# A change to a kernel

A Trainium2 kernel in raw Bass. Each change is traced through the code before it is run; then its result is given, and at the end why.

## The inputs

From the reference program:

~~~python
kernel_name = 'mk_vit_tower_postln_d4_tok_img256_r4_822c09'
~~~

The reference program's inputs, by name, type and shape:

~~~text
x: float32 [16, 3, 96, 96]
L0_tok_W: float32 [64, 768]
L0_tok_b: float32 [64]
L0_attn_ln_w: float32 [64]
L0_attn_ln_b: float32 [64]
L0_attn_Wu: float32 [64, 128]
L0_attn_bu: float32 [128]
L0_attn_Wv: float32 [64, 128]
L0_attn_bv: float32 [128]
L0_attn_Wbase: float32 [64, 128]
L0_attn_bbase: float32 [128]
L0_attn_q_w: float32 [1, 128]
L0_attn_q_b: float32 [1, 128]
L0_attn_k_w: float32 [1, 128]
L0_attn_k_b: float32 [1, 128]
L0_attn_w_rel: float32 [2047]
L0_attn_Wo: float32 [128, 64]
L0_attn_bo: float32 [64]
L0_ffn_gate_w: float32 [64, 8]
L0_ffn_gate_b: float32 [8]
L0_ffn_w1: float32 [8, 64, 256]
L0_ffn_b1: float32 [8, 256]
L0_ffn_w2: float32 [8, 256, 64]
L0_ffn_b2: float32 [8, 64]
L1_attn_nu_log: float32 [64]
L1_attn_theta_log: float32 [64]
L1_attn_gamma_log: float32 [64]
L1_attn_B_re: float32 [64, 64]
L1_attn_B_im: float32 [64, 64]
L1_attn_C_re: float32 [64, 64]
L1_attn_C_im: float32 [64, 64]
L1_ffn_router_w: float32 [8, 64]
L1_ffn_w1: float32 [8, 64, 64]
L1_ffn_b1: float32 [8, 64]
L1_ffn_w2: float32 [8, 64, 64]
L1_ffn_b2: float32 [8, 64]
L2_attn_Wq: float32 [64, 64]
L2_attn_Wk: float32 [64, 64]
L2_attn_Wv: float32 [64, 64]
L2_attn_Wo: float32 [64, 64]
L2_ffn_gamma: float32 [64]
L2_ffn_beta: float32 [64]
L2_ffn_Wr: float32 [64, 8]
L2_ffn_br: float32 [8]
L2_ffn_W1: float32 [8, 64, 128]
L2_ffn_b1: float32 [8, 128]
L2_ffn_W2: float32 [8, 128, 64]
L2_ffn_b2: float32 [8, 64]
L3_attn_W: float32 [64, 64]
L3_ffn_W1: float32 [64, 256]
L3_ffn_b1: float32 [256]
L3_ffn_Wg: float32 [256, 8]
L3_ffn_bg: float32 [8]
L3_ffn_Wd: float32 [8, 256, 64]
L3_ffn_bd: float32 [8, 64]
~~~

## The kernel

This version passes the check below. Parts that the changes do not touch are left out, as marked.

~~~python
from contextlib import ExitStack
import numpy as np
import concourse.bass as bass
from concourse import mybir
ALU = mybir.AluOpType
ACT = mybir.ActivationFunctionType
AX = mybir.AxisListType.X
F32 = mybir.dt.float32
BF16 = mybir.dt.bfloat16
I16, I32 = mybir.dt.int16, mybir.dt.int32
P = 128
IMAGES, SIDE, PATCH, CHANNELS = 16, 96, 16, 3
POS = (SIDE // PATCH) ** 2
TOK = IMAGES * POS
D = 64
HALF = TOK // 2
TT, NT = 96, HALF // 96
PER = IMAGES // 2
IN_K = CHANNELS * PATCH * PATCH // P
E = 8
CAP = -(-5 * TOK // (4 * E))
MPE = 1024
HEADS, DH, TOP = 4, 16, 8
SPAD = 40
QT = 5
LAST, HALF_KEYS = QT - 1, POS // 2
SCORE_UNITS = [(j, g) for j in (0, 1) for g in range(j + 1)] + [(LAST, s) for s in range(3)] \
    + [(j, g) for j in (2, 3) for g in range(j + 1)]
FT = 5
NEG = -1.0e30
EPS = 1e-5
FMAX = 3.4028234e38
PI = float(np.pi)
WIDTHS = [
# ... lines 35 to 48 left out
OFF = {}
# ... lines 50 to 53 left out
WCOLS = _at
GROUPS = {"tok": ("tok_w", "gamma_log"), "a0": ("bu", "bo_row"), "f0": ("gate_w", "w1_0"), "f0b": ("w2_0", "w2_0"),
          "cen": ("lru_c1", "b2_2"), "r1": ("lru_b1", "w1_1"), "r2": ("wq2", "w1_2"), "r3": ("W3", "Wd")}
CONST_WIDTHS = [("ident", P), ("ident2", P), ("centre", P), ("mean", 2), ("rope_c", POS), ("rope_s", POS), ("sign", 1),
                ("first", E), ("slot_id", E)]
COFF = {}
# ... lines 60 to 63 left out
CCOLS = _at
BCONST_WIDTHS = [("ones_tri", 2 * TT), ("ident", P), ("id2", D), ("selk", (QT + 1) * P), ("slot_base", 2 * NT * E)]
BOFF = {}
# ... lines 67 to 70 left out
BCOLS = _at
SEL1, SEL2 = 2 * E * P, E * P
SLOT_STEP = 1024
SAT = 3.3895313892515355e38
LIMIT_A = 2.0 ** -64
LIMIT_B = 0.5 * (1 + 2.0 ** -20) * 2.0 ** 64 / SAT
SEMS = """tok_w const bconst sels maskk patch0 patch1 patch2 patch3 patch4 patch5
# ... lines 78 to 88 left out
k_done q_done v2_done q_hi q_rest q_mid q_low q_parts k_parts k_bcast v2_ready score_mm score_red late_keys late_keys_in top_in top_out top_sum sub2 exp2_out norm2
prob2 prob2_t prob2_copied ctx2_done ctx2_ready
x3_done x3_ready s3_done h3_t h3_copied exp3_in exp3_out p3_ready p3_t p3_copied0 p3_copied1
h3_ready y3_done comb3_done wd_c logits3_T logits3_in bias3 bias3_c bias3_split hres hres_in tile3 ss
out_act out_dve stored""".split()
def tower(nc, patches, weights, consts, bconsts, sels, maskk, iota, rows0, bias3, scratch, out):
    with ExitStack() as ctx:
        def sb(name, shape, dt=F32):
            return ctx.enter_context(nc.sbuf_tensor(name, shape, dt))
        S = {n: ctx.enter_context(nc.semaphore(n)) for n in SEMS}
        X = sb("patch_sb", [P, IN_K, TOK])
        WT = sb("weights_sb", [P, WCOLS])
        CT = sb("consts_sb", [P, CCOLS])
        BT = sb("bconsts_sb", [P, BCOLS], BF16)
        SL = sb("selectors", [P, SEL1 + SEL2], BF16)
        def w(name, rows=P, r0=0):
            a, b = OFF[name]
            return WT[r0:r0 + rows, a:b]
        def c(name, rows=P, r0=0):
            a, b = COFF[name]
            return CT[r0:r0 + rows, a:b]
        def cb(name, rows=P, r0=0):
            a, b = BOFF[name]
            return BT[r0:r0 + rows, a:b]
        HP = sb("h", [P, HALF])
        XN = sb("xn", [P, HALF])
        XC = sb("centred", [P, HALF])
        SQ = sb("squares", [P, HALF])
        SD = sb("std", [P, 4 * NT])
        WRG, BRC = sb("router2_gamma", [P, 2 * E]), sb("router2_bias", [TT, E])
        RS = sb("rstd", [TT, 4 * NT])
# ... lines 120 to 123 left out
        V = sb("v_sb", [P, 8, P])
        RT = sb("rope_tables", [P, 4, POS])
        QP, QS, KP, KS = (sb(n, [P, TOK]) for n in ("qp", "qs", "kp", "ks"))
        QF, KF = sb("q_rot", [P, TOK]), sb("k_rot", [P, TOK])
        ST, KT = sb("s_biased", [P, 8, POS]), sb("kernel_T", [P, 8, POS])
        UC = sb("u_ctx", [P, TOK])
        lg = sb("logits_sb", [P, 2 * NT, E])
        ex = sb("exp_sb", [P, 2 * NT, E])
        t8 = [sb(f"gate_tmp{i}", [P, 2 * NT, E]) for i in range(4)]
        m6 = [sb(f"gate_col{i}", [P, 2 * NT]) for i in range(6)]
        ohb = sb("onehot_bf", [TT, 2 * NT, E], BF16)
        comb = sb("combine", [P, 2 * NT, E])
# ... lines 136 to 138 left out
        CTF = sb("combine_parts_T32", [P, HALF])
        idle_in = sb("idle_operand", [P, 512], BF16)
        RING, GRING = 8, 4
        HR = sb("hidden", [P, RING, 2, HALF])
        HG = sb("hidden_gated", [P, GRING, 2, HALF])
        DT = HR[0:CAP, :, :, :]
        SLOTS = E * CAP
        x_flat = X[:, :, :].rearrange("p k t -> p (k t)")
        x_bf = x_flat.bitcast(BF16)
        DS = [x_bf[0:TT, i * SLOTS:(i + 1) * SLOTS] for i in range(2 * NT)]
        in_x, n_x = NT * SLOTS, 2 * NT * D
        XR = x_flat[0:TT, in_x:in_x + n_x].rearrange("p (i d) -> p i d", d=D)
        XP = [x_bf[0:TT, 2 * (in_x + n_x) + j * n_x:2 * (in_x + n_x) + (j + 1) * n_x].rearrange("p (i d) -> p i d", d=D)
              for j in range(3)]
        IO = sb("slot_iota", [TT, SLOTS], I16)
        BR0 = sb("bias0_row", [P, E * D])
        XK = sb("x0_tok", [TT, 2 * NT, D])
        slot = sb("slot_of_token", [TT, 2 * NT])
        SLB = KP[:, :].rearrange("p (h n) -> p h n", h=2)
        XD = sb("x0_slots", [P, SLOTS // 2])
        HD = [[x[:, 0:4 * CAP] for x in pair] for pair in ((U, B1), (B2, UC))]
        YP, YN = (x[0:CAP, 0:E * D].rearrange("p (s f) -> p s f", s=2) for x in (KS, QP))
        YS = QF[0:CAP, 0:E * D].rearrange("p (e d) -> p e d", d=D)
        PB = QS[:, 0:HALF]
        RY, RX = sb("guard_y", [P, HALF]), sb("limits_y", [P, HALF])
# ... lines 164 to 172 left out
        WC, WS = sb("lru_wc", [P, TOK]), sb("lru_ws", [P, TOK])
        QA = sb("q_parts12", [P, QT * P], BF16)
        QB = sb("q_part3_sel", [P, (QT + 1) * P], BF16)
        q2b = sb("q2_tmp", [D, QT * P], BF16)
        qres = sb("q_rest", [P, QT * P])
        KB = sb("k_parts_img", [P, POS * D], BF16)
        k1f = sb("k_rest", [TT, NT * P])
        kp3 = sb("k_parts_tok", [TT, 3, NT * P], BF16)
        SC = sb("scores", [P, QT, HEADS, SPAD])
        REP = sb("scores_rest", [P, QT, HEADS, SPAD])
        PR = sb("probs", [P, QT, HEADS, 64])
        top = sb("top8", [P, QT, HEADS, 8])
        X1 = X[:, :, :].rearrange("p k t -> p (k t)")
        SE = X1[:, 0:QT * HEADS * SPAD].rearrange("p (j h s) -> p j h s", j=QT, h=HEADS)
        TE = X1[:, QT * HEADS * SPAD:QT * HEADS * (SPAD + 8)].rearrange("p (j h s) -> p j h s", j=QT, h=HEADS)
        CUT = ((0, 3, 24), (3, QT, SPAD))
        d20 = [sb(f"row_stat{i}", [P, QT * HEADS]) for i in range(2)]
        PT = sb("probs_T", [P, 2, QT * P])
        VB = sb("v_blockdiag", [P, 2, IMAGES, 2 * DH])
        CX = sb("ctx2_sb", [P, HALF])
        XT = sb("x3_T", [P, HALF])
# ... lines 194 to 196 left out
        ET = sb("probs3_T", [POS, 8, P])
        HB = sb("h_by_image", [POS, PER, P])
        HH = HR[:, 0:2, :, :].rearrange("p c h n -> p c (h n)")
        BR = sb("bias3_rows", [65, E * D])
        BT3, BR3 = sb("bias3_bf", [65, E * D], BF16), KF[0:65, 0:E * D]
        BD3 = sb("bias3_parts", [65, E * D], BF16)
        one3 = sb("ones_bf", [65, P], BF16)
        YM = X[:, :, :].rearrange("p k t -> p (k t)")[:, 0:FT * (E + 1) * D].rearrange("p (i d e) -> p i d e", e=E + 1, d=D)
        def pieces3(q):
            return ((0, D // 2), (D // 2, D)) if q >= FT - 2 else ((0, D),)
        def y3(q, a, b):
            bank = (4, 0, 1, 2, 3)[q] if a == 0 else {FT - 2: G + 1, FT - 1: MB}[q]
            return PS[0:64 if q == 0 else P, bank, 0:(b - a) * E]
        LT = sb("logits3_T", [P, P + 64])
        R = sb("residual", [P, FT, D])
        R2, ss = sb("residual_sq", [P, FT, D]), sb("square_sums", [P, FT])
        O = sb("out_sb", [P, FT, D])
        warm = sb("table_warm", [1, 32])
        PS = ctx.enter_context(nc.psum_tensor("ps", [P, 8, 512], F32))
        ZA, ZB, G, YB, MB = 0, 2, 4, 6, 7
        def two(bank, rows=P, r0=0):
            return PS[r0:r0 + rows, bank:bank + 2, 0:HALF]
        def flat2(bank, n, rows=P):
            return PS[0:rows, bank:bank + 2, :].rearrange("p b f -> p (b f)")[:, 0:n]
        def halves(ap):
            return ap.rearrange("p (h n) -> p h n", h=2)
# ... lines 223 to 225 left out
        psBC2 = PS[:, G, 0:HALF]
        psL = PS[0:TT, MB, 0:2 * NT * E].rearrange("p (i e) -> p i e", e=E)
        psN = PS[0:TT, MB, 64:64 + 2 * NT * E].rearrange("p (i e) -> p i e", e=E)
        psCT = PS[0:8 * E, MB, 128:128 + HALF // 2].bitcast(BF16)
        def cols(t):
            return slice(t * TT, (t + 1) * TT)
        psQ = PS[:, ZB:ZB + 2, 0:320].rearrange("p h (j r) -> p h j r", j=QT)
        def slots(x):
            return x[:, :].rearrange("p (j h r) -> p h j r", j=QT, h=2)
        def key_rows(engine, part, h):
            at = 64 + part * IMAGES + h * PER
            engine.dma_start(KB[at:at + PER, :], kp3[:, part, h * NT * D:(h + 1) * NT * D]).then_inc(S["k_bcast"], 16)
        def strips(x):
            return x.rearrange("p (n t) -> p t n", t=NT)
        def in_strips(x):
            return x.rearrange("p (t n) -> p t n", t=NT)
        def rows(h):
            return slice(h * 64, h * 64 + 64)
        def img(b):
            return (b % 2) * 64, b // 2
        FFN = {1: E // 2, 2: E}
        BASE = {1: 0, 2: E // 2}
        CHUNKS = E // 2 + E
        GATE_AT = {1: [G, ZA, ZB, G], 2: [G, ZA, G, ZB, ZA, G, ZB, ZA]}
        def staged(x):
            return x.rearrange("p (g s f) -> p s g f", g=2, s=2)
# ... lines 252 to 254 left out
        def bias0(s, g, j):
            at = 2 * (4 * g + 2 * s) + j
            return w("b1_0")[:, at:at + 1]
        def token_ids():
            return SLB[0:CAP, :, :].rearrange("p h n -> p (h n)")
        def put_rows(engine, e):
            return engine.tensor_scalar(DT[:, e, :, :].rearrange("p h n -> p (h n)"), token_ids(),
                                        c("slot_id", CAP)[:, e:e + 1], None, ALU.is_equal)
        block = ctx.enter_context(nc.Block())
        @block.sync
        def _(sp):
            def load(group, sem):
                a, b = OFF[GROUPS[group][0]][0], OFF[GROUPS[group][1]][1]
                sp.dma_start(WT[:, a:b], weights[:, a:b]).then_inc(S[sem], 16)
            load("tok", "tok_w")
            for k in range(IN_K):
                sp.dma_start(X[:, k, :], patches[k]).then_inc(S[f"patch{k}"], 16)
            sp.dma_start(CT[:, :], consts).then_inc(S["const"], 16)
            load("a0", "w_a0")
            load("cen", "w_cen")
            load("f0", "w_f0")
            sp.dma_start(BT[:, :], bconsts).then_inc(S["bconst"], 16)
            sp.dma_start(IO[:, :], iota).then_inc(S["iota0"], 16)
            sp.wait_ge(S["filled"], 4)
            sp.dma_start(BR0[0:1, :], rows0).then_inc(S["rows0"], 16)
            sp.wait_ge(S["rows_zero"], 4)
            sp.dma_start(SL[0:8 * E, :], sels).then_inc(S["sels"], 16)
            load("f0b", "w_f0b")
            load("r1", "w_r1")
            sp.dma_start(KB[112:120, :], maskk).then_inc(S["maskk"], 16)
            sp.wait_ge(S["zero3"], 3)
            sp.dma_start(BR[0:65:32, :], bias3).then_inc(S["bias3"], 16)
            for g in ("r2", "r3"):
                load(g, "w_" + g)
            for part in range(3):
                sp.wait_ge(S["k_parts"], part + 1)
                key_rows(sp, part, 0)
            for q in range(FT):
                if q < FT - 1:
                    sp.wait_ge(S["out_act"], q + 1)
                else:
                    sp.wait_ge(S["out_dve"], 1)
                if q == 0:
                    for h in range(2):
                        sp.dma_start(out[h * HALF + 2 * P:(h + 1) * HALF, :], O[32 * h:32 * h + 32, 0, :])\
                            .then_inc(S["stored"], 16)
                else:
                    at = ((q - 1) // 2) * HALF + ((q - 1) % 2) * P
                    sp.dma_start(out[at:at + P, :], O[:, q, :]).then_inc(S["stored"], 16)
            sp.wait_ge(S["stored"], 6 * 16)
        @block.gpsimd
        def _(pool):
            steps = [0]
            def link(ins):
                steps[0] += 1
                ins.then_inc(S["pool_step"], 1)
                pool.wait_ge(S["pool_step"], steps[0])
            def split_tokens():
                for h in range(2):
                    at = slice(h * NT, (h + 1) * NT)
                    pool.wait_ge(S["x0_ready"], (h + 1) * NT)
                    link(pool.tensor_copy(XP[0][:, at, :], XK[:, at, :]))
                    link(pool.tensor_tensor(XR[:, at, :], XK[:, at, :], XP[0][:, at, :], ALU.subtract))
                    link(pool.tensor_copy(XP[1][:, at, :], XR[:, at, :]))
                    pool.tensor_tensor(XP[2][:, at, :], XR[:, at, :], XP[1][:, at, :], ALU.subtract)\
                        .then_inc(S["x0_parts"], 1)
            def gates32(n):
                pool.wait_ge(S["comb_t"], n)
                pool.tensor_copy(CTF[0:8 * E, :], CT3[0:8 * E, :]).then_inc(S["ctf_ready"], 1)
# ... lines 324 to 373 left out
            pool.tensor_copy(KB[0:64, :].rearrange("p (s e) -> p s e", s=POS),
                             cb("id2", 64).unsqueeze(1).to_broadcast([64, POS, D])).then_inc(S["idrep"], 1)
            pool.wait_ge(S["idrep"], 1)
            pool.tensor_copy(QB[64:120, :], cb("selk", 56, 64)).then_inc(S["idrep"], 1)
            pool.wait_ge(S["idrep"], 2)
            pool.wait_ge(S["w_r2"], 16)
# ... lines 380 to 391 left out
                                   d20[1][:, a * HEADS:b * HEADS].unsqueeze(2).to_broadcast([P, (b - a) * HEADS, keys]),
                                   ALU.mult).then_inc(S["norm2"], 1)
            gates32(2)
            pool.wait_ge(S["bias3_c"], 1)
            link(pool.tensor_copy(BD3[0:1, :], BR[0:1, :]))
            for r in (32, 64):
                link(pool.tensor_copy(BT3[r:r + 1, :], BR[r:r + 1, :]))
            link(pool.tensor_tensor(BD3[32:33, :], BR[32:33, :], BT3[32:33, :], ALU.subtract))
            link(pool.tensor_tensor(BR3[64:65, :], BR[64:65, :], BT3[64:65, :], ALU.subtract))
            link(pool.tensor_copy(BT3[64:65, :], BR3[64:65, :]))
            pool.tensor_tensor(BD3[64:65, :], BR3[64:65, :], BT3[64:65, :], ALU.subtract).then_inc(S["bias3_split"], 1)
        @block.tensor
        def _(pe):
            mm = pe.matmul
            def idle(n, bank):
                for _ in range(n):
                    mm(PS[:, bank, :], idle_in[:, 0:P], idle_in[:, :], start=True, stop=True)
            def variance(k):
                idle(2, ZA)
                pe.wait_ge(S["sq"], k + 1)
                for t in range(NT):
                    last = mm(psVar[:, 2 * t:2 * t + 2], SQ[:, cols(t)], c("mean"),
                              start=True, stop=True)
                last.then_inc(S["var"], 1)
            def broadcast(dst, at):
                for t in range(NT):
                    for h in range(2):
                        last = mm(dst[rows(h), cols(t)], RS[:, at + 2 * t + h:at + 2 * t + h + 1].to_broadcast([TT, D]),
                                  c("ident", TT)[:, 0:TT], start=True, stop=True)
                last.then_inc(S["bc"], 1)
            def spread(k):
                bank = {1: ZB, 4: MB}.get(k, ZA)
                idle(0 if k in (1, 3, 4) else 3, bank)
                pe.wait_ge(S["rs"], k + 1)
                broadcast(psBC, 0)
                idle(1 if k == 1 else 2, bank)
            def residual(name, stop=False):
                mm(psY, c(name), HP[:, :], start=True, stop=stop, skip_group_check=True)
            def logits(n, src, weight):
                for t in range(NT):
                    last = mm(PS[0:TT, MB, 2 * E * t:2 * E * (t + 1)], src[:, cols(t)], weight, start=True, stop=True)
                last.then_inc(S["logits"], 1)
# ... lines 434 to 438 left out
                def up(ch):
                    z = ZA if ch % 2 == 0 else ZB
                    if ch >= 2:
                        pe.wait_ge(S["act_out"], BASE[n] + ch - 1)
                    for h in range(2):
                        last = mm(PS[:, z + h, 0:HALF], w1[rows(h), ch, :], src[rows(h), :], start=True, stop=True)
                    last.then_inc(S["z_done"], 1)
                def gate(g, bank, after=None):
                    if after is not None:
                        pe.wait_ge(S["gated"], BASE[n] + after + 1)
                    for h in range(2):
                        last = mm(PS[:, bank + h, 0:HALF], sel[:, g, h, :], CT3[:, :], start=True, stop=True)
                    last.then_inc(S["gates"], 1)
                def down(ch):
                    pe.wait_ge(S["gated"], BASE[n] + ch + 1)
                    for h in range(2):
                        last = mm(PS[rows(h), YB, 0:HALF], w2[:, ch, :], HG[:, ch % GRING, h, :],
                                  start=False, stop=(ch == chunks - 1), skip_group_check=True)
                    last.then_inc(S["y_done"], 1)
                def bias2(start):
                    pe.wait_ge(S["ctf_ready"], n)
                    mm(psY, w(f"b2_{n}"), CTF[:, :], start=start, stop=False, skip_group_check=True)
# ... lines 461 to 506 left out
            def before_down(s):
                mm(psS[s].rearrange("p (g f) -> p g f", g=2), ones[:, 0:CAP], staged(BR0[:, :])[:, s],
                   start=True, stop=False, skip_group_check=True)
# ... lines 510 to 513 left out
                def dispatch(i):
                    pe.wait_ge(S["disp"], i + 1)
                    for j in range(3):
                        for g in range(2):
                            last = mm(psD[rows(g), :], XP[j][:, i, :], DS[i][:, g * slots:(g + 1) * slots],
                                      start=(i == j == 0), stop=(i == 2 * NT - 1 and j == 2), skip_group_check=True)
                    return last
                def up(s):
                    pe.wait_ge(S["xd_in"], s + 1)
                    for r in range(2):
                        for ch in range(2):
                            for g in range(2):
                                j = 2 * r + ch
                                last = mm(PS[:, 2 * s + g, j * CAP:(j + 1) * CAP], w1[rows(g), 2 * s + r, ch, :],
                                          XD[rows(g), (2 * s + r) * CAP:(2 * s + r + 1) * CAP],
                                          start=True, stop=True)
                    last.then_inc(S["z0"], 1)
                def down(s):
                    for r in range(2):
                        for g in range(2):
                            e = 4 * g + 2 * s + r
                            pe.wait_ge(S["h0_act" if g == 0 else "h0_dve"], 4 * s + 2 * r + 2)
                            for ch in range(2):
                                last = mm(psS[s][:, (2 * g + r) * D:(2 * g + r + 1) * D], HD[s][g][:, (2 * r + ch) * CAP:(2 * r + ch + 1) * CAP], w2[:, e, ch, :],
                                          start=False, stop=(ch == 1), skip_group_check=True)
                    last.then_inc(S["ys_done"], 1)
                def bring_back(s):
                    pe.wait_ge(S["ys_in"], s + 1)
                    for g in range(2):
                        for r in range(2):
                            e = 4 * g + 2 * s + r
                            pe.wait_ge(S["put"], 4 * s + 2 * g + r + 1)
                            for h in range(2):
                                last = mm(psBack[rows(h), :], YS[:, e, :], DT[:, e, h, :],
                                          start=(s == g == r == 0), stop=(s == g == r == 1), skip_group_check=True)
                    return last
# ... lines 550 to 836 left out
            for ch in range(2):
# ... lines 838 to 840 left out
                last.then_inc(S["z_done"], 1)
            def n3(q):
                return 64 if q == 0 else P
            def tok3(q, ch):
                return HH[:, ch, 4 * P:TOK] if q == 0 else HH[:, ch, (q - 1) * P:q * P]
            for h in range(2):
                mm(PS[32 * h:32 * h + 32, YB, 0:D], HP[:, 2 * P:HALF], c("ident")[:, rows(h)], start=True, stop=True)
            for b in range(2):
                last = mm(PS[:, YB, D + b * P:D + (b + 1) * P], HP[:, b * P:(b + 1) * P], c("ident"),
                          start=True, stop=True)
            last.then_inc(S["hres"], 1)
            pe.wait_ge(S["bias3_split"], 1)
            wd = w("Wd").rearrange("p (c f) -> p c f", c=2)
            def bias(q, a=0, b=D):
                mm(y3(q, a, b), one3[:, 0:n3(q)], BD3[:, a * E:b * E], start=True, stop=False, skip_group_check=True)
            def part(q, ch, a=0, b=D):
                return mm(y3(q, a, b), tok3(q, ch), wd[:, ch, a * E:b * E], start=False, stop=(ch == 1),
                          skip_group_check=True)
            def logits_T(ch):
                for q in range(1, FT):
                    mm(PS[32 * (q - 1):32 * (q - 1) + E, MB, 0:P], w("Wg")[:, ch * E:(ch + 1) * E], tok3(q, ch),
                       start=False, stop=(ch == 1), skip_group_check=True)
                return mm(PS[0:E, MB, P:P + 64], w("Wg")[:, ch * E:(ch + 1) * E], tok3(0, ch),
                          start=False, stop=(ch == 1), skip_group_check=True)
            bias(0)
            mm(PS[:, MB, 0:P + 64], idle_in[:, 0:P], idle_in[:, 0:P + 64], start=True, stop=False, skip_group_check=True)
            pe.wait_ge(S["h3_ready"], 2)
            logits_T(0)
            pe.wait_ge(S["h3_ready"], 4)
            logits_T(1).then_inc(S["logits3_T"], 1)
            pe.wait_ge(S["wd_c"], 2)
            part(0, 0)
            pe.wait_ge(S["logits3_in"], 1)
            mm(PS[:, G + 1, E:FT * E].rearrange("p (g e) -> p g e", e=E), LT[:, 0:P],
               c("ident").rearrange("p (g r) -> p g r", r=32)[:, :, 0:E], start=True, stop=True)
            mm(PS[0:64, G + 1, 0:E], LT[:, P:P + 64], c("ident")[:, 0:E], start=True, stop=True)\
                .then_inc(S["logits"], 1)
            part(0, 1).then_inc(S["y3_done"], 1)
            for q in range(1, FT):
                for a, b in pieces3(q):
                    if q == FT - 2 and a > 0:
                        pe.wait_ge(S["exp_in"], 4)
                    bias(q, a, b)
                    part(q, 0, a, b)
                    part(q, 1, a, b).then_inc(S["y3_done"], 1)
        @block.scalar
        def _(act):
            steps = [0]
            def link(ins):
                steps[0] += 1
                ins.then_inc(S["act_step"], 1)
                act.wait_ge(S["act_step"], steps[0])
            def square(k, sem, count):
                act.wait_ge(S[sem], count)
                if k == 4:
                    act.activation(in_strips(SQ[:, :]), strips(psY), ACT.Square).then_inc(S["sq"], 1)
                else:
                    act.activation(SQ[:, :], psY, ACT.Square).then_inc(S["sq"], 1)
                act.wait_ge(S["var"], k + 1)
                if k == 5:
                    act.activation(SD[0:TT, 2 * NT:4 * NT], psVar, ACT.Sqrt, bias=eps[0:TT, 1:2], scale=1.0 + EPS)\
                       .then_inc(S["sd"], 1)
                act.activation(SD[0:TT, 0:2 * NT], psVar, ACT.Sqrt, bias=eps[0:TT, 0:1]).then_inc(S["sd"], 1)
            tables = [0]
            def table(func):
                tables[0] += 1
                act.activation(warm[:, tables[0]:tables[0] + 1], warm[:, 0:1], func)
            def hidden(n, func, chunk):
                for ch in chunk:
                    at = BASE[n] + ch
                    act.wait_ge(S["z_done"], at + 1)
                    if at >= RING:
                        act.wait_ge(S["gated"], at - RING + 1)
                    act.activation(HR[:, at % RING, :, :], two(ZA if ch % 2 == 0 else ZB), func,
                                   bias=w(f"b1_{n}")[:, ch:ch + 1]).then_inc(S["act_out"], 1)
            act.wait_ge(S["tok_w"], 16)
            link(act.activation(par[:, 0:1], w("nu"), ACT.Exp))
# ... lines 918 to 928 left out
            act.wait_ge(S["proj_base"], 1)
            act.activation(halves(B1[:, :]), two(ZA), ACT.Silu, bias=w("bbase")).then_inc(S["silu_base"], 1)
            act.wait_ge(S["proj_base_sw"], 1)
            act.activation(halves(B2[:, :]), two(G), ACT.Silu, bias=w("bbase_sw")).then_inc(S["silu_base"], 1)
            act.wait_ge(S["silu_base"], 2)
            for dst, src, nm_ in ((QP, B1, "q_%s"), (QS, B2, "q_%s_sw")):
# ... lines 935 to 983 left out
            for hp in range(2):
                for h in range(2):
                    act.activation(VB[hp * 64:hp * 64 + POS, :, h * PER:(h + 1) * PER, hp * DH:(hp + 1) * DH],
                                   PS[hp * 64:hp * 64 + POS, G + h, 0:256].rearrange("p (b a d) -> p a b d", a=2, d=DH),
                                   ACT.Copy).then_inc(S["v2_ready"], 1)
            act.wait_ge(S["late_keys"], 1)
            act.activation(SC[0:96, LAST, :, HALF_KEYS:POS],
# ... lines 991 to 998 left out
            act.wait_ge(S["prob2_t"], 2)
            act.activation(PT[:, 1, :], flat2(ZB, QT * P), ACT.Copy).then_inc(S["prob2_copied"], 1)
            act.wait_ge(S["ctx2_done"], 1)
            act.activation(CX[:, :].rearrange("p (b n) -> p b n", n=POS),
                           PS[:, MB, 0:PER * SPAD].rearrange("p (b n) -> p b n", n=SPAD)[:, :, 0:POS],
                           ACT.Copy).then_inc(S["ctx2_ready"], 1)
            square(5, "acc", 5)
            table(ACT.Gelu)
            act.wait_ge(S["w_r2"], 16)
            hidden(2, ACT.Gelu, range(1))
            act.wait_ge(S["exp_in"], 3)
            act.activation(m6[2][0:TT, :], m6[1][0:TT, :], ACT.Tanh, scale=0.5).then_inc(S["exp_out"], 1)
            hidden(2, ACT.Gelu, range(1, E))
            table(ACT.Sqrt)
            square(6, "y_done", CHUNKS)
            table(ACT.Exp)
            act.wait_ge(S["x3_done"], 1)
            act.activation(XT[:, :], PS[:, ZB, 0:HALF], ACT.Copy).then_inc(S["x3_ready"], 1)
            act.wait_ge(S["h3_t"], 1)
            act.activation(HB[:, :, :].rearrange("p b d -> p (b d)"), flat2(G, PER * P, POS), ACT.Copy)\
# ... lines 1019 to 1030 left out
            for ch in range(2):
                act.wait_ge(S["z_done"], CHUNKS + ch + 1)
                for dst, a, b in ((HH[:, ch, 0:4 * P], 0, 2 * P), (HH[:, ch, 4 * P:TOK], 2 * P, HALF)):
                    act.activation(halves(dst), two(ZA if ch == 0 else ZB)[:, :, a:b], ACT.Gelu,
                                   bias=w("b1_3")[:, ch:ch + 1]).then_inc(S["h3_ready"], 1)
            act.wait_ge(S["logits3_T"], 1)
            act.activation(LT[:, :], PS[:, MB, 0:P + 64], ACT.Copy).then_inc(S["logits3_in"], 1)
            table(ACT.Exp)
            act.wait_ge(S["exp_in"], 4)
            act.activation(ex[:, 0:FT, :], t8[0][:, 0:FT, :], ACT.Exp).then_inc(S["exp_out"], 1)
            act.wait_ge(S["hres"], 1)
            act.activation(YM[0:64, 0, :, E], PS[0:64, YB, 0:D], ACT.Copy).then_inc(S["hres_in"], 1)
            act.activation(YM[:, 1:FT, :, E].rearrange("p (h b) d -> p h b d", b=2),
                           PS[:, YB, D:D + 2 * P].rearrange("p (b h d) -> p h b d", b=2, h=2), ACT.Copy)\
               .then_inc(S["hres_in"], 1)
            table(ACT.Sqrt)
            def squares3(q):
                p = 64 if q == 0 else P
                act.wait_ge(S["tile3"], q + 1)
                act.activation(R2[0:p, q, :], R[0:p, q, :], ACT.Square, accum_out=ss[0:p, q:q + 1]).then_inc(S["ss"], 1)
            def root3(a, b):
                act.wait_ge(S["ss"], b)
                act.activation(SD[:, a:b], ss[:, a:b], ACT.Sqrt, bias=eps[:, 0:1], scale=1.0 / D).then_inc(S["sd"], 1)
            def out3(q):
                p = 64 if q == 0 else P
                act.activation(O[0:p, q, :], R[0:p, q, :], ACT.Copy, scale=m6[5][0:p, q:q + 1]).then_inc(S["out_act"], 1)
            for q in range(3):
                squares3(q)
# ... lines 1059 to 1069 left out
        def _(dve):
            steps = [0]
            def step(ins):
                steps[0] += 1
                ins.then_inc(S["dve_step"], 1)
            def sync():
                dve.wait_ge(S["dve_step"], steps[0])
            def link(ins):
                step(ins)
                sync()
            def centre_rows(a, parts, groups, sem):
                x = WT[0:parts, a:a + groups * D].rearrange("p (g d) -> p g d", d=D)
                link(dve.tensor_reduce(csum[0:parts, 0:groups], x, AX, ALU.add))
                sums = csum[0:parts, 0:groups].unsqueeze(2).to_broadcast([parts, groups, D])
                dve.scalar_tensor_tensor(x, sums, -1.0 / D, x, ALU.mult, ALU.add).then_inc(S[sem], 1)
            def variance(k):
                dve.wait_ge(S["sq"], k + 1)
                if k == 4:
                    dve.tensor_copy(in_strips(XC[:, :]), strips(psY)).then_inc(S["xc"], 1)
                else:
                    dve.tensor_copy(XC[:, :], psY).then_inc(S["xc"], 1)
                dve.wait_ge(S["sd"], k + 1 if k < 5 else k + 2)
                n = 4 * NT if k == 5 else 2 * NT
                dve.reciprocal(RS[:, 0:n], SD[0:TT, 0:n]).then_inc(S["rs"], 1)
            def normalise(k, dst, sem, spread=psBC):
                dve.wait_ge(S["bc"], k + 1 if k < 5 else k + 2)
                dve.tensor_tensor(dst, XC[:, :], spread, ALU.mult).then_inc(S[sem], 1)
            def col(x, p, n):
                return x[0:p, 0:n].unsqueeze(2).to_broadcast([p, n, E])
            def t_(x, p, n):
                return x[0:p, 0:n, :]
            def top_first(dst, score, best, tmp, mxi, p, n):
                link(dve.tensor_tensor(t_(tmp, p, n), t_(score, p, n), col(best, p, n), ALU.is_equal))
                link(dve.tensor_tensor(t_(tmp, p, n), t_(tmp, p, n),
                                       c("first", p).unsqueeze(1).to_broadcast([p, n, E]), ALU.mult))
                link(dve.tensor_reduce(mxi[0:p, 0:n], t_(tmp, p, n), AX, ALU.max))
                if dst is not None:
                    link(dve.tensor_tensor(t_(dst, p, n), t_(tmp, p, n), col(mxi, p, n), ALU.is_equal))
            def turned_gates(n):
                dve.wait_ge(S["comb_turned"], n)
                dve.tensor_copy(CT3[0:8 * E, :], psCT).then_inc(S["comb_t"], 1)
                if n == 2:
                    normalise(5, HP[:, :], "hp", psY)
            def top2(n):
# ... lines 1114 to 1117 left out
                sync()
                dve.tensor_tensor(m6[1][0:p, :], best[0:p, :, 1], best[0:p, :, 0], ALU.subtract).then_inc(S["exp_in"], 1)
                step(dve.tensor_tensor(t_(first, p, k), t_(lg, p, k), best[0:p, :, 0:1].to_broadcast([p, k, E]),
                                       ALU.is_equal))
# ... lines 1122 to 1124 left out
                def mark(i):
                    step(dve.match_replace(kept[0:p, i, :], best[0:p, i, :], lg[0:p, i, :], 3 * NEG))
# ... lines 1127 to 1149 left out
            def gate_hidden(n):
                for ch in range(FFN[n]):
                    at = BASE[n] + ch
                    dve.wait_ge(S["act_out"], at + 1)
                    if at >= GRING:
                        dve.wait_ge(S["y_done"], at - GRING + 1)
                    dve.wait_ge(S["gates"], at + 1)
                    dve.tensor_tensor(HG[:, at % GRING, :, :], HR[:, at % RING, :, :], two(GATE_AT[n][ch]), ALU.mult)\
                       .then_inc(S["gated"], 1)
# ... lines 1159 to 1161 left out
            dve.memset(CTF[:, :], 0.0).then_inc(S["rows_zero"], 1)
            dve.memset(comb3[:, :, 3 * E:4 * E], 0.0).then_inc(S["rows_zero"], 1)
            dve.memset(BD3[:, :], 0.0).then_inc(S["zero3"], 1)
            dve.memset(one3[:, :], 1.0).then_inc(S["zero3"], 1)
            dve.memset(BR[:, :], 0.0).then_inc(S["zero3"], 1)
            dve.wait_ge(S["tok_w"], 16)
            centre_rows(OFF["tok_w"][0], P, IN_K, "rows_c")
# ... lines 1169 to 1183 left out
            def imgs(x):
                return x[:, :].rearrange("p (b n) -> p b n", b=IMAGES)
            def parity(x):
                return x[:, :].rearrange("p (q a n) -> p a q n", a=2, n=POS)
            def each_image(table):
                return table.unsqueeze(1).to_broadcast([P, IMAGES, POS])
# ... lines 1190 to 1231 left out
            def in_order(x):
                return x.rearrange("p (h t) e -> p h t e", h=2)
            def by_tile(x):
                return x.rearrange("p (t h) e -> p h t e", h=2)
# ... lines 1236 to 1249 left out
                def put(s):
                    for g in range(2):
                        for r in range(2):
                            put_rows(dve, 4 * g + 2 * s + r).then_inc(S["put"], 1)
                def relu(s):
                    dve.wait_ge(S["z0"], s + 1)
                    for j in range(4):
                        dve.tensor_scalar(HD[s][1][:, j * CAP:(j + 1) * CAP], PS[:, 2 * s + 1, j * CAP:(j + 1) * CAP],
                                          bias0(s, 1, j), 0.0, ALU.add, ALU.max).then_inc(S["h0_dve"], 1)
                def finite(s):
                    dve.wait_ge(S["ys_done"], s + 1)
                    step(dve.tensor_scalar(YP[:, s, :], psS[s], 0.0, SAT, ALU.max, ALU.min))
                    step(dve.tensor_scalar(YN[:, s, :], psS[s], 0.0, -SAT, ALU.min, ALU.max))
                    sync()
                    dve.tensor_tensor(staged(YS[:, :, :].rearrange("p e d -> p (e d)"))[:, s], YP[:, s, :].rearrange("p (g f) -> p g f", g=2),
                                      YN[:, s, :].rearrange("p (g f) -> p g f", g=2),
                                      ALU.add).then_inc(S["ys_in"], 1)
# ... lines 1267 to 1292 left out
            def by_image(ap):
                return ap[:, :].rearrange("p (h b n) -> p h b n", h=2, b=8)
            def over_images(tab):
                return tab[:, :].unsqueeze(1).unsqueeze(1).to_broadcast([P, 2, 8, POS])
# ... lines 1297 to 1313 left out
            def by_half(x):
                return x.rearrange("p (h t e) -> p h t e", h=2, t=NT)
# ... lines 1316 to 1372 left out
            dve.scalar_tensor_tensor(b3, b3_sums.unsqueeze(1).to_broadcast([65, D, E]), -1.0 / D, b3, ALU.mult, ALU.add)\
               .then_inc(S["bias3_c"], 1)
            variance(5)
            dve.wait_ge(S["bc"], 6)
# ... lines 1377 to 1383 left out
            dve.wait_ge(S["w_r3"], 16)
            dve.wait_ge(S["bias3_c"], 1)
            wd = w("Wd").rearrange("p (c d e) -> p c d e", c=2, e=E)
            wd_sums = csum[:, E:3 * E].rearrange("p (c e) -> p c e", c=2)
            step(dve.tensor_reduce(wd_sums, w("Wd").rearrange("p (c d e) -> p c e d", c=2, e=E), AX, ALU.add))
            def s3(h):
                return PS[:, ZA + h, 0:4 * POS].rearrange("p (q m) -> p q m", q=4)
            def half3(x, h):
                return x[:, 4 * h:4 * h + 4]
            def row3(x, h):
                return half3(x, h).unsqueeze(2).to_broadcast([P, 4, POS])
# ... lines 1395 to 1407 left out
            def centre_wd(ch):
                dve.scalar_tensor_tensor(wd[:, ch], wd_sums[:, ch].unsqueeze(1).to_broadcast([P, D, E]), -1.0 / D,
                                         wd[:, ch], ALU.mult, ALU.add).then_inc(S["wd_c"], 1)
            sync()
            centre_wd(0)
# ... lines 1413 to 1421 left out
            link(dve.tensor_reduce(m6[0][:, 0:FT], lg[:, 0:FT, :], AX, ALU.max))
            dve.tensor_tensor(t8[0][:, 0:FT, :], lg[:, 0:FT, :], col(m6[0], P, FT), ALU.subtract).then_inc(S["exp_in"], 1)
            top_first(t8[2], lg, m6[0], t8[1], m6[1], P, FT)
            dve.wait_ge(S["exp_out"], 4)
            link(dve.tensor_reduce(m6[2][:, 0:FT], ex[:, 0:FT, :], AX, ALU.add))
            link(dve.reciprocal(m6[3][:, 0:FT], m6[2][:, 0:FT]))
            dve.tensor_tensor(comb[:, 0:FT, :], t8[2][:, 0:FT, :], col(m6[3], P, FT), ALU.mult).then_inc(S["comb3_done"], 1)
            dve.wait_ge(S["comb3_done"], 1)
            def rows3(q):
                return 64 if q == 0 else P
            def gated3(q, a, b):
                p = rows3(q)
                step(dve.tensor_tensor(YM[0:p, q, a:b, 0:E],
                                       y3(q, a, b).rearrange("p (d e) -> p d e", e=E),
                                       comb[0:p, q, :].unsqueeze(1).to_broadcast([p, b - a, E]), ALU.mult))
            def summed3(q, a, b):
                p = rows3(q)
                dve.wait_ge(S["hres_in"], 1 if q == 0 else 2)
                sync()
                ins = dve.tensor_reduce(R[0:p, q, a:b], YM[0:p, q, a:b, :], AX, ALU.add)
                if b == D:
                    ins.then_inc(S["tile3"], 1)
                else:
                    step(ins)
            def rstd3(n, a, b):
                dve.wait_ge(S["sd"], 10 + n)
                dve.reciprocal(m6[5][:, a:b], SD[:, a:b]).then_inc(S["rs"], 1)
            done = 0
            for q in range(FT):
                if q == FT - 1:
                    rstd3(0, 0, 3)
                for a, b in pieces3(q):
                    done += 1
                    dve.wait_ge(S["y3_done"], done)
                    gated3(q, a, b)
                    if q == FT - 1 and b == D:
                        rstd3(1, 3, 4)
                    summed3(q, a, b)
# ... lines 1460 to 1463 left out
def _constants():
    cst = np.zeros((P, CCOLS), np.float32)
    bcs = np.zeros((P, BCOLS), np.float32)
    def put(dst, off, name, a, r0=0):
        s, e = off[name]
        dst[r0:r0 + a.shape[0], s:e] = a.reshape(a.shape[0], -1)
# ... lines 1470 to 1480 left out
    put(cst, COFF, "first", np.tile(E - np.arange(E), (P, 1)))
# ... lines 1482 to 1485 left out
    put(bcs, BOFF, "slot_base", np.tile(SLOT_STEP * np.arange(E), 2 * NT).reshape(1, -1))
# ... lines 1487 to 1494 left out
    put(bcs, BOFF, "selk", np.tile(hit, (3, 1)).astype(np.float32), 64)
# ... lines 1496 to 1507 left out
def _pack(i):
    pk = np.zeros((P, WCOLS), np.float32)
    def put(name, a, r0=0):
        s, e = OFF[name]
        pk[r0:r0 + a.shape[0], s:e] = a.reshape(a.shape[0], -1)
    def col(name, a):
        put(name, a.reshape(-1, 1))
    def both(name, a):
        put(name, a)
        put(name, a, 64)
    def diag(name, a):
        r, n = a.shape
        s, e = OFF[name]
        pk[0:r, s:s + n] = a
        pk[r:2 * r, s + n:e] = a
    def over(name, a):
        put(name, np.tile(a.reshape(1, -1), (P, 1)))
    def swap(a):
        return np.concatenate([a[..., 64:], a[..., :64]], -1)
    put("tok_w", i["L0_tok_W"].T.reshape(IN_K, P, D).transpose(1, 0, 2))
    put("tok_b_row", np.tile(i["L0_tok_b"], 2).reshape(1, -1))
# ... lines 1529 to 1544 left out
    at = np.arange(POS)
    both("bias_rel", i["L0_attn_w_rel"][MPE - 1 + at[:, None] - at[None, :]])
    put("Wo", i["L0_attn_Wo"])
    put("bo_row", np.tile(i["L0_attn_bo"], 2).reshape(1, -1))
    def parts(name, b2):
        diag(name, np.tile(b2, (4, 1)))
# ... lines 1551 to 1587 left out
def kernel(**inputs):
# ... lines 1589 to 1594 left out
    arrays = {
# ... lines 1596 to 1601 left out
        "iota": np.tile((SLOT_STEP * np.arange(E)[:, None] + np.arange(CAP)[None, :] + 1).reshape(1, -1), (TT, 1))
        .astype(np.int16),
        "rows0": i["L0_ffn_b2"].reshape(1, -1),
        "bias3": np.tile(i["L3_ffn_bd"].T.reshape(1, -1), (3, 1)).astype(np.float32),
    }
    nc = bacc.Bacc("TRN2", target_bir_lowering=False, num_devices=1)
    args = [nc.dram_tensor(n, a.shape, mybir.dt.from_np(a.dtype), kind="ExternalInput").ap()
            for n, a in arrays.items()]
    scratch = nc.dram_tensor("k_scratch", (3, TOK, D), BF16, kind="Internal").ap()
    out = nc.dram_tensor("out_0", (TOK, D), F32, kind="ExternalOutput").ap()
# ... lines 1612 to 1615 left out
~~~

## The check

Each version is built for the chip and then run in the instruction-level simulator with its race detector on. The run must end, and the outputs must be finite and agree with the reference within bounds. A version can fail by a data race, a semaphore race, a deadlock, NaN or inf, wrong values, a read of memory that it has not written, or a refusal by the build. The simulator fills memory that was never written with NaN and refuses most reads of bytes that still belong to an earlier tile. The race detector takes semaphore waits and drains, with what follows from them, as order. Queue order serves between TensorE's matmuls and transposes, except in the row-tile case below; on another engine it does not order a compute instruction's write after an earlier compute instruction's read, whatever the distance. It also counts as data races, when nothing orders them, two engines on one PSUM bank and 32-partition quadrant, reads included; two matmuls from different row tiles of one tiling mode into one bank and quadrant; and two Pool instructions in which different Q7 cores both read or both write the same 16 partitions, the cores being counted from each operand's start partition. A wait on an engine's compute instruction covers its earlier compute instructions. Most reads of SBUF or PSUM bytes last written under another tensor's name are refused, padding included.

## Change 1, to the kernel above

~~~diff
--- before.py
+++ after.py
@@ -71,6 +71,7 @@
 BCOLS = _at
 SEL1, SEL2 = 2 * E * P, E * P
 SLOT_STEP = 1024
+OUT_OF_CHOICE = 2.0 ** 126
 SAT = 3.3895313892515355e38
 LIMIT_A = 2.0 ** -64
 LIMIT_B = 0.5 * (1 + 2.0 ** -20) * 2.0 ** 64 / SAT
@@ -89,7 +90,7 @@
 k_done q_done v2_done q_hi q_rest q_mid q_low q_parts k_parts k_bcast v2_ready score_mm score_red late_keys late_keys_in top_in top_out top_sum sub2 exp2_out norm2
 prob2 prob2_t prob2_copied ctx2_done ctx2_ready
 x3_done x3_ready s3_done h3_t h3_copied exp3_in exp3_out p3_ready p3_t p3_copied0 p3_copied1
-h3_ready y3_done comb3_done wd_c logits3_T logits3_in bias3 bias3_c bias3_split hres hres_in tile3 ss
+h3_ready y3_done pen3_ones pen3_ready pen3_t pen3_in wd_c logits3_T logits3_in bias3 bias3_c bias3_split hres hres_in tile3 ss
 out_act out_dve stored""".split()
 def tower(nc, patches, weights, consts, bconsts, sels, maskk, iota, rows0, bias3, scratch, out):
     with ExitStack() as ctx:
@@ -199,9 +200,12 @@
         HH = HR[:, 0:2, :, :].rearrange("p c h n -> p c (h n)")
         BR = sb("bias3_rows", [65, E * D])
         BT3, BR3 = sb("bias3_bf", [65, E * D], BF16), KF[0:65, 0:E * D]
-        BD3 = sb("bias3_parts", [65, E * D], BF16)
-        one3 = sb("ones_bf", [65, P], BF16)
-        YM = X[:, :, :].rearrange("p k t -> p (k t)")[:, 0:FT * (E + 1) * D].rearrange("p (i d e) -> p i d e", e=E + 1, d=D)
+        OUT_AT = 96
+        BD3 = sb("bias3_parts", [OUT_AT + E, E * D], BF16)
+        x_tiles = X[:, :, :].rearrange("p k t -> p (k t)")
+        RES3, MX3 = (x_tiles[:, i * FT * D:(i + 1) * FT * D].rearrange("p (q d) -> p q d", d=D) for i in range(2))
+        PEN3 = x_tiles[0:OUT_AT + E, 2 * FT * D:2 * FT * D + HALF].bitcast(BF16)
+        pen3 = sb("out_of_choice", [P, FT, E], BF16)
         def pieces3(q):
             return ((0, D // 2), (D // 2, D)) if q >= FT - 2 else ((0, D),)
         def y3(q, a, b):
@@ -226,6 +230,7 @@
         psBC2 = PS[:, G, 0:HALF]
         psL = PS[0:TT, MB, 0:2 * NT * E].rearrange("p (i e) -> p i e", e=E)
         psN = PS[0:TT, MB, 64:64 + 2 * NT * E].rearrange("p (i e) -> p i e", e=E)
+        psPen = PS[OUT_AT:OUT_AT + E, MB, 0:HALF].bitcast(BF16)
         psCT = PS[0:8 * E, MB, 128:128 + HALF // 2].bitcast(BF16)
         def cols(t):
             return slice(t * TT, (t + 1) * TT)
@@ -282,7 +287,7 @@
             load("f0b", "w_f0b")
             load("r1", "w_r1")
             sp.dma_start(KB[112:120, :], maskk).then_inc(S["maskk"], 16)
-            sp.wait_ge(S["zero3"], 3)
+            sp.wait_ge(S["zero3"], 2)
             sp.dma_start(BR[0:65:32, :], bias3).then_inc(S["bias3"], 16)
             for g in ("r2", "r3"):
                 load(g, "w_" + g)
@@ -392,6 +397,10 @@
                                    d20[1][:, a * HEADS:b * HEADS].unsqueeze(2).to_broadcast([P, (b - a) * HEADS, keys]),
                                    ALU.mult).then_inc(S["norm2"], 1)
             gates32(2)
+            pool.memset(PEN3[:, :], 1.0).then_inc(S["pen3_ones"], 1)
+            pool.wait_ge(S["pen3_ones"], 1)
+            link(pool.tensor_copy(BD3[OUT_AT:OUT_AT + E, :].rearrange("p (d e) -> p d e", e=E),
+                                  c("ident", E, OUT_AT)[:, OUT_AT:OUT_AT + E].unsqueeze(1).to_broadcast([E, D, E])))
             pool.wait_ge(S["bias3_c"], 1)
             link(pool.tensor_copy(BD3[0:1, :], BR[0:1, :]))
             for r in (32, 64):
@@ -851,38 +860,53 @@
             last.then_inc(S["hres"], 1)
             pe.wait_ge(S["bias3_split"], 1)
             wd = w("Wd").rearrange("p (c f) -> p c f", c=2)
-            def bias(q, a=0, b=D):
-                mm(y3(q, a, b), one3[:, 0:n3(q)], BD3[:, a * E:b * E], start=True, stop=False, skip_group_check=True)
             def part(q, ch, a=0, b=D):
-                return mm(y3(q, a, b), tok3(q, ch), wd[:, ch, a * E:b * E], start=False, stop=(ch == 1),
-                          skip_group_check=True)
+                mm(y3(q, a, b), tok3(q, ch), wd[:, ch, a * E:b * E], start=(ch == 0), stop=False, skip_group_check=True)
+            def choose(q, a=0, b=D):
+                at = slice(0, 64) if q == 0 else slice(64 + (q - 1) * P, 64 + q * P)
+                mm(y3(q, a, b), PEN3[:, at], BD3[:, a * E:b * E], start=False, stop=True, skip_group_check=True)\
+                    .then_inc(S["y3_done"], 1)
             def logits_T(ch):
                 for q in range(1, FT):
                     mm(PS[32 * (q - 1):32 * (q - 1) + E, MB, 0:P], w("Wg")[:, ch * E:(ch + 1) * E], tok3(q, ch),
                        start=False, stop=(ch == 1), skip_group_check=True)
                 return mm(PS[0:E, MB, P:P + 64], w("Wg")[:, ch * E:(ch + 1) * E], tok3(0, ch),
                           start=False, stop=(ch == 1), skip_group_check=True)
-            bias(0)
             mm(PS[:, MB, 0:P + 64], idle_in[:, 0:P], idle_in[:, 0:P + 64], start=True, stop=False, skip_group_check=True)
             pe.wait_ge(S["h3_ready"], 2)
             logits_T(0)
+            pe.wait_ge(S["wd_c"], 2)
+            part(0, 0)
             pe.wait_ge(S["h3_ready"], 4)
             logits_T(1).then_inc(S["logits3_T"], 1)
-            pe.wait_ge(S["wd_c"], 2)
-            part(0, 0)
+            part(0, 1)
             pe.wait_ge(S["logits3_in"], 1)
             mm(PS[:, G + 1, E:FT * E].rearrange("p (g e) -> p g e", e=E), LT[:, 0:P],
                c("ident").rearrange("p (g r) -> p g r", r=32)[:, :, 0:E], start=True, stop=True)
             mm(PS[0:64, G + 1, 0:E], LT[:, P:P + 64], c("ident")[:, 0:E], start=True, stop=True)\
                 .then_inc(S["logits"], 1)
-            part(0, 1).then_inc(S["y3_done"], 1)
+            for ch in range(2):
+                part(1, ch)
+            part(2, 0)
+            pe.wait_ge(S["pen3_ready"], 1)
+            pe.transpose(psPen[:, 0:64], pen3[0:64, 0, :], cb("ident", 64)[:, 0:64])
             for q in range(1, FT):
+                last = pe.transpose(psPen[:, 64 + (q - 1) * P:64 + q * P], pen3[:, q, :], cb("ident"))
+            last.then_inc(S["pen3_t"], 1)
+            part(2, 1)
+            pe.wait_ge(S["pen3_ones"], 1)
+            pe.wait_ge(S["pen3_in"], 1)
+            choose(0)
+            choose(1)
+            pe.wait_ge(S["pen3_in"], 2)
+            choose(2)
+            for q in range(FT - 2, FT):
                 for a, b in pieces3(q):
                     if q == FT - 2 and a > 0:
                         pe.wait_ge(S["exp_in"], 4)
-                    bias(q, a, b)
                     part(q, 0, a, b)
-                    part(q, 1, a, b).then_inc(S["y3_done"], 1)
+                    part(q, 1, a, b)
+                    choose(q, a, b)
         @block.scalar
         def _(act):
             steps = [0]
@@ -1039,10 +1063,14 @@
             act.wait_ge(S["exp_in"], 4)
             act.activation(ex[:, 0:FT, :], t8[0][:, 0:FT, :], ACT.Exp).then_inc(S["exp_out"], 1)
             act.wait_ge(S["hres"], 1)
-            act.activation(YM[0:64, 0, :, E], PS[0:64, YB, 0:D], ACT.Copy).then_inc(S["hres_in"], 1)
-            act.activation(YM[:, 1:FT, :, E].rearrange("p (h b) d -> p h b d", b=2),
+            act.activation(RES3[0:64, 0, :], PS[0:64, YB, 0:D], ACT.Copy).then_inc(S["hres_in"], 1)
+            act.activation(RES3[:, 1:FT, :].rearrange("p (h b) d -> p h b d", b=2),
                            PS[:, YB, D:D + 2 * P].rearrange("p (b h d) -> p h b d", b=2, h=2), ACT.Copy)\
                .then_inc(S["hres_in"], 1)
+            act.wait_ge(S["pen3_t"], 1)
+            act.wait_ge(S["pen3_ones"], 1)
+            for a, b in ((0, 64 + P), (64 + P, TOK)):
+                act.activation(PEN3[OUT_AT:OUT_AT + E, a:b], psPen[:, a:b], ACT.Copy).then_inc(S["pen3_in"], 1)
             table(ACT.Sqrt)
             def squares3(q):
                 p = 64 if q == 0 else P
@@ -1162,7 +1190,6 @@
             dve.memset(CTF[:, :], 0.0).then_inc(S["rows_zero"], 1)
             dve.memset(comb3[:, :, 3 * E:4 * E], 0.0).then_inc(S["rows_zero"], 1)
             dve.memset(BD3[:, :], 0.0).then_inc(S["zero3"], 1)
-            dve.memset(one3[:, :], 1.0).then_inc(S["zero3"], 1)
             dve.memset(BR[:, :], 0.0).then_inc(S["zero3"], 1)
             dve.wait_ge(S["tok_w"], 16)
             centre_rows(OFF["tok_w"][0], P, IN_K, "rows_c")
@@ -1422,23 +1449,21 @@
             link(dve.tensor_reduce(m6[0][:, 0:FT], lg[:, 0:FT, :], AX, ALU.max))
             dve.tensor_tensor(t8[0][:, 0:FT, :], lg[:, 0:FT, :], col(m6[0], P, FT), ALU.subtract).then_inc(S["exp_in"], 1)
             top_first(t8[2], lg, m6[0], t8[1], m6[1], P, FT)
+            dve.tensor_scalar(pen3[:, :, :], t8[2][:, 0:FT, :], -1.0, OUT_OF_CHOICE, ALU.add, ALU.mult).then_inc(S["pen3_ready"], 1)
             dve.wait_ge(S["exp_out"], 4)
             link(dve.tensor_reduce(m6[2][:, 0:FT], ex[:, 0:FT, :], AX, ALU.add))
             link(dve.reciprocal(m6[3][:, 0:FT], m6[2][:, 0:FT]))
-            dve.tensor_tensor(comb[:, 0:FT, :], t8[2][:, 0:FT, :], col(m6[3], P, FT), ALU.mult).then_inc(S["comb3_done"], 1)
-            dve.wait_ge(S["comb3_done"], 1)
             def rows3(q):
                 return 64 if q == 0 else P
-            def gated3(q, a, b):
+            def chosen3(q, a, b):
                 p = rows3(q)
-                step(dve.tensor_tensor(YM[0:p, q, a:b, 0:E],
-                                       y3(q, a, b).rearrange("p (d e) -> p d e", e=E),
-                                       comb[0:p, q, :].unsqueeze(1).to_broadcast([p, b - a, E]), ALU.mult))
+                step(dve.tensor_reduce(MX3[0:p, q, a:b], y3(q, a, b).rearrange("p (d e) -> p d e", e=E), AX, ALU.max))
             def summed3(q, a, b):
                 p = rows3(q)
                 dve.wait_ge(S["hres_in"], 1 if q == 0 else 2)
                 sync()
-                ins = dve.tensor_reduce(R[0:p, q, a:b], YM[0:p, q, a:b, :], AX, ALU.add)
+                ins = dve.scalar_tensor_tensor(R[0:p, q, a:b], MX3[0:p, q, a:b], m6[3][0:p, q:q + 1], RES3[0:p, q, a:b],
+                                               ALU.mult, ALU.add)
                 if b == D:
                     ins.then_inc(S["tile3"], 1)
                 else:
@@ -1453,7 +1478,7 @@
                 for a, b in pieces3(q):
                     done += 1
                     dve.wait_ge(S["y3_done"], done)
-                    gated3(q, a, b)
+                    chosen3(q, a, b)
                     if q == FT - 1 and b == D:
                         rstd3(1, 3, 4)
                     summed3(q, a, b)
~~~

### Trace

1. The hunks, in order.
- `OUT_OF_CHOICE = 2.0 ** 126` is added.
- Semaphores: `comb3_done` goes; `pen3_ones`, `pen3_ready`, `pen3_t`, `pen3_in` come.
- `BD3` grows to 104 rows; `one3` and `YM` go; `RES3`, `MX3`, `PEN3` alias `X`; `pen3` is new.
- `psPen`: bank `MB` = 7, partitions 96:104, bf16 view.
- SP: the `zero3` wait drops from 3 to 2.
- Pool: memset of `PEN3`, identity rows into `BD3[96:104]`.
- PE: `bias` goes, `part(q, 0)` opens each group, `choose` closes it, five transposes are added, the `wd_c` wait moves up.
- ACT: the residual goes to `RES3`; `psPen` is copied to `PEN3` in two pieces.
- DVE: the `one3` memset goes; `pen3` is computed; `chosen3` takes a max; `summed3` scales and adds.

2. Layout in `X`. A row holds 6 · 576 = 3456 fp32. `FT * D` = 320, so `RES3` is 0:320, `MX3` 320:640 and `PEN3` 640:928. That is 288 fp32 = 576 bf16 = `TOK`. The three are disjoint and in bounds, all under the name `patch_sb`. `psPen` is 288 fp32 columns, inside one bank.

3. `zero3`. Two increments remain, from the `BD3` and `BR` memsets, both on DVE. The wait for 2 is met by the `BR` memset, which the `bias3` DMA needs. The count agrees.

4. Does the Pool memset overwrite live data? Columns 640:928 overlap `SE` (0:800) and `TE` (800:960). The memset follows `gates32(2)`, whose `pool.wait_ge(S["comb_t"], n)` is met by DVE's `turned_gates(2)`. That copy depends on layer-2 routing, which comes after `ctx2_ready`, `prob2_t` and the `norm2` products. So the attention readers are covered by a semaphore chain. Part of that chain, and lines 164 to 172 and 194 to 196, are left out; no printed alias of `X` is live in layer 3 apart from the new ones.

5. Pool neighbours. The `CTF` copy and the memset both start at partition 0, so the same cores serve the same partitions. The copy into `BD3[96:104]` starts at 96, so core 0 writes and reads partitions that core 6 served before. `pool.wait_ge(S["pen3_ones"], 1)` sits between them and covers every earlier Pool instruction. The copy is wrapped in `link`, which orders it before the bias splits and so before `bias3_split`. DVE's zero fill of `BD3` precedes `comb_t` 2 and is covered by it. PE waits `bias3_split` 1 before any `choose`. All operands are SBUF, which Pool may touch.

6. Banks of `y3`: q0 → 4, q1 → 0, q2 → 1, q3 → 2 then 5, q4 → 3 then 7.
- `part(0, 0)` writes bank 4 later than the removed `bias(0)` did. It reads `HH[:, 0, 512:576]`, written at `h3_ready` 2.
- `part(0, 1)` follows `h3_ready` 4.
- Banks 0 and 1 are `ZA`, read by the Gelu of ch 0, done at `h3_ready` 2. Banks 2 and 3 are done at 4.
- Bank 5 is rewritten only after `exp_in` 4.
- Bank 7 is rewritten by `part(4, 0, 32, 64)` after `pe.wait_ge(S["pen3_in"], 2)`, so ACT's reads of `psPen` have ended.

7. Transposes into bank 7, quadrant 3. ACT's `LT` copy reads all of `PS[:, MB, 0:192]`; `pe.wait_ge(S["logits3_in"], 1)` precedes the transposes. Shapes: input [64, 8] gives [8, 64] at columns 0:64; inputs [128, 8] give [8, 128] at 64, 192, 320, 448, ending at 576. All inputs start at partition 0, so only row tile 0 is used. The Trainium skill, "PSUM — Partial Sum Buffer", says a 2-byte transpose writes aligned pairs, overwrites, and clears only the written-bits of its bank and quadrant. All runs here are even and word-aligned, so earlier columns keep their data. The open groups lie in banks 4, 0 and 1, which those clears do not reach.

8. Is an output at partition 96 legal? The Trainium skill, "TensorE: Matmul & The Clock Gate", allows output starts at 0/32/64/96 and describes a transpose as a matmul with a mode set. `logits_T` writes `PS[96:104]` for q = 4. On a separate limit for a transpose's output partition the Trainium skill does not say. By the stated rule the operand is legal; this stays the least tested new operand.

9. `PEN3` rows 96:104. ACT waits `pen3_t` 1, attached to the last transpose, and `pen3_ones` 1, which orders its write after the memset. The first copy covers 0:192 and the second 192:576. `choose(0)` reads 0:64 and `choose(1)` reads 64:192, after `pen3_in` 1, disjoint from the second copy. `choose(2)` reads 192:320 after `pen3_in` 2; q = 4 reads 448:576. Both increments come from ACT alone. Rows 0:96 come from the memset, which PE waits for too.

10. Deadlock? `pen3_ready` follows `top_first` and stands before `dve.wait_ge(S["exp_out"], 4)`; it needs only `logits`, which PE increments before its `pen3_ready` wait. ACT reaches `pen3_t` after `exp_in` 4 and `hres`, both independent of it. The `wd_c` 2 wait now precedes `logits3_T`. `centre_wd(1)` is left out; PE already needed `wd_c` 2 before `logits`, and the only printed waiter on `logits3_T` is ACT. `y3_done`: three `choose` calls plus 2 · 2 pieces give 7, in the order DVE's `done` runs from 1 to 7. No cycle appears.

11. DVE hazards. `pen3` reads `t8[2]`, whose last write is linked. With `comb3_done` gone, `m6[3]` is guarded by `link(dve.reciprocal(...))`. `summed3` calls `sync()` after `chosen3`'s `step` and waits `hres_in` for `RES3`. Its inputs are SBUF tensors starting at partition 0. Each `MX3` piece is written once, after the same `y3_done` waits that guarded `YM`. For q = 0 only `pen3[0:64]` is transposed, so rows 64:128 of that tile reach nothing.

12. Values. `(onehot − 1) · 2^126` is 0 for the chosen expert and −2^126 otherwise, exact in bf16. `choose` contracts over 104 rows. Ones times rows 0, 32, 64 give the three bias parts, the other rows below 96 are zero, and rows 96:104 give Σ pen[e′] · δ(e′, e) = pen[e]. One non-zero term per column keeps the sum at about −8.5e37, finite. The max over e returns the chosen expert's output plus bias. Times `m6[3]` plus the residual, this equals the old sum over `comb · y` and the residual slot. Token order matches: q = 0 uses logits columns 0:E and `PEN3` 0:64, tile q uses 64 + (q − 1) · 128. Each group opens with `start=True` at ch 0 in its own bank.

13. Weighing. No certain fault follows from the printed lines. The riskiest new access is PE's overwrite of bank 7 while ACT copies `psPen`, closed by `pe.wait_ge(S["pen3_in"], 2)`; next is the early memset into `X`, closed by the `comb_t` wait. The residual risks are a refusal of the transpose output at partition 96 and an unseen alias of `X`. The version is expected to pass.

Verdict before the run: it passes the check (chance of passing: 60 in 100).

### Result

The version passed the check. It also gave the right result on a Trainium2 chip.

## Why change 1 passed

A near version failed with a data race:

~~~text
RaceCondition: Serialization hazard (Pool instruction with Q7 core 6 writing SBUF partitions 96-111 then Pool instruction with Q7 core 0 writing SBUF partitions 96-111): the earlier instruction is Pool instruction #94 and engine Pool is only synchronized with Pool instructions through #92 when the current instruction issues; two Q7 cores both reading, or both writing, the same 16 SBUF partitions at the same time can corrupt data and hang the Pool engine (seen on trn2 hardware). Make the Pool engine wait for the earlier instruction's completion before it issues the current one.
Earlier instruction:
[cut]
~~~

From that version to this one:

~~~diff
--- before.py
+++ after.py
@@ -399,4 +399,5 @@
             gates32(2)
             pool.memset(PEN3[:, :], 1.0).then_inc(S["pen3_ones"], 1)
+            pool.wait_ge(S["pen3_ones"], 1)
             link(pool.tensor_copy(BD3[OUT_AT:OUT_AT + E, :].rearrange("p (d e) -> p d e", e=E),
                                   c("ident", E, OUT_AT)[:, OUT_AT:OUT_AT + E].unsqueeze(1).to_broadcast([E, D, E])))
~~~

The tightest place is the pair of new Pool instructions. `pool.memset(PEN3[:, :], 1.0)` starts at partition 0 and spans `OUT_AT + E` = 104 rows, so partitions 96 to 103 fall to Q7 core 6. The next copy writes `BD3[OUT_AT:OUT_AT + E, :]`, which starts at partition 96, so the same partitions fall to core 0. The tensors differ and share no bytes; the hazard is two cores writing in one 16-partition group at once.

The rule comes from the message: two Q7 cores both reading or both writing the same 16 partitions must be ordered, here by a wait on the earlier instruction's completion. The Trainium skill, "GPSIMD Engine Reference", agrees that consecutive Pool instructions are no barrier between cores.

The near version lacked `pool.wait_ge(S["pen3_ones"], 1)`. Its message names core 6, then core 0, writing partitions 96-111, the earlier instruction being #94. The names are cut, but the printed lines identify the pair: the memset writes those partitions through core 6 directly before the copy, the `CTF` copy covers only partitions 0 to 63, and the copy into `BD3` is the write that starts at 96. `link` waits only after the copy, so it cannot order this pair. The added wait is met by the memset's own increment and also covers the `CTF` copy before it.

The other tight place is bank 7: `part(4, 0, 32, 64)` overwrites partitions that ACT reads through `psPen`, and `pe.wait_ge(S["pen3_in"], 2)` orders it; its removal was not run.

The trace in hindsight. Step 5 decided it: it counted core 0 for the copy starting at 96 against core 6 for the memset and quoted the `pen3_ones` wait. Step 13 ranked bank 7 and the memset into `X` as riskiest and left out the Pool pair, the one fault a run shows. Step 4 rested on left-out routing and attention lines, step 6 on the left-out read of bank 5 behind `exp_in` 4, step 10 on the unseen `centre_wd(1)`, step 12 on the unseen contents of `ident`. The result settles step 8's doubt, since the transposes into partition 96 built and gave right values on the chip, and shows no conflicting alias of `X`.

To carry over. When a change adds neighbouring Pool instructions whose operands start at different partitions, count the Q7 cores from each start partition. Where two cores both write or both read one 16-partition group, even in different tensors, look for a wait that covers the earlier instruction (its own increment or a later Pool compute instruction's), or a drain, placed before the later one.
